# Graph attention layer: normalisation, edge-type mask, multi-head attention, output projection with residual

A Trainium2 kernel in Tile, and a series of changes to it. Each change is traced through the code, then its result is given.

The kernel normalises 384 rows, projects them with v, q, iv and k weight chunks in slots 0 to 31, and then runs a list of tasks for the iq and ik chunks, the attention and the output projection. Each weight is split into a high and a low plane on ScalarE and VectorE (the low planes of chunks 0 and 1 on GpSimd), and TensorE forms three products per pair into PSUM banks of tags `g`, `s` and `a`. GpSimd, VectorE and DMA build the edge mask by scattering into DRAM tables, and VectorE merges it into `ma`. In the last phase a small model picks the task with the earliest start among those whose dependencies have ended, takes TensorE tasks in the order of `pe`, and calls `fn()` on the spot, so picking order is program order. Data waits and slot releases follow from that program order.

## The inputs

The reference program's inputs, by name, type and shape:

~~~text
x: float32 [384, 1024]
src: int32 [6528]
dst: int32 [6528]
edge_type_5: int32 [6528]
L0_gnn_edge_type_weights: float32 [4]
L0_gnn_wq: float32 [1024, 1024]
L0_gnn_bq: float32 [1024]
L0_gnn_wk: float32 [1024, 1024]
L0_gnn_bk: float32 [1024]
L0_gnn_wv: float32 [1024, 1024]
L0_gnn_bv: float32 [1024]
L0_gnn_wiq: float32 [1024, 1024]
L0_gnn_biq: float32 [1024]
L0_gnn_wik: float32 [1024, 1024]
L0_gnn_bik: float32 [1024]
L0_gnn_wiv: float32 [1024, 1024]
L0_gnn_biv: float32 [1024]
L0_gnn_wo: float32 [1024, 1024]
L0_gnn_bo: float32 [1024]
~~~

## The kernel

This version passes the check below.

~~~python
from contextlib import ExitStack
import concourse.bass as bass
import concourse.tile as tile
from concourse import mybir
from concourse.masks import make_identity
from concourse._compat import with_exitstack
F32 = mybir.dt.float32
F32R = mybir.dt.float32r
I32 = mybir.dt.int32
F16 = mybir.dt.float16
PSC = 32768.0
LN_PSC = 10.397207708399179
BF16 = mybir.dt.bfloat16
AF = mybir.ActivationFunctionType
OP = mybir.AluOpType
AX = mybir.AxisListType
N, D, NT, KT, NP = 384, 1024, 3, 8, 8
E = 6528
EC = E // 128
CELLS = N * N
EPS = 1e-5
@with_exitstack
def gnn_kernel(ctx: ExitStack, tc: tile.TileContext, x, edges, erows, etw, wq, wk, wv, wiq, wik, wiv, wo,
               bcol, bo, out):
    nc = tc.nc
    const = ctx.enter_context(tc.tile_pool(name="const", bufs=1))
    big = ctx.enter_context(tc.tile_pool(name="big", bufs=1))
    wpool = ctx.enter_context(tc.tile_pool(name="wpool", bufs=4))
    work = ctx.enter_context(tc.tile_pool(name="work", bufs=2))
    psum = ctx.enter_context(tc.tile_pool(name="psum", bufs=2, space=bass.MemoryType.PSUM))
    dram = ctx.enter_context(tc.tile_pool(name="dram", bufs=1, space=bass.MemoryType.DRAM))
    ctx.enter_context(tc.manual_schedule())
    ACT, DVE, POOL, SP = nc.scalar, nc.vector, nc.gpsimd, nc.sync
    EB = 6
    NTAB, RNG = 3, EC // 3
    JI = [0, 1, 3, 5, 8, 11, 14, RNG]
    WARM = (20, 6, 0)
    PRE, RATE, RATE2, AVLAG = 11.3, 2.72, 2.72, 6
    ON_POOL = {(j, 1) for j in range(24)}
    SUMS = {w: 1 for w in range(5, 16)}
    SUMS.update({w: 1 + w % 2 for w in range(16, 24)})
    SUMS.update({w: 1 for w in range(24, 32)})
    SUMS[24] = 2
    DETECTS = (0, 3, 6, 2, 2, 2, 4, 4, 4, 2, 2, 2, 2, 2, 2, 2)
    def bank(tag):
        return psum.tile([128, 512], F32, tag=tag, name=tag, bufs={"g": 3, "a": 1, "s": 4}[tag])
    def gtile(tag):
        return big.tile([128, 2, KT, N], F32R, tag=tag, name=tag)
    chunks = [("v", m) for m in range(8)] + [("q", m) for m in range(8)]
    chunks += [("iv", k) for k in range(8)] + [("k", m) for m in range(8)]
    for p in range(8):
        chunks += [("iq", p), ("ik", p)]
    chunks += [("o", k) for k in range(8)]
    W = {"v": wv, "q": wq, "k": wk, "iq": wiq, "ik": wik, "iv": wiv, "o": wo}
    raw, whl = {}, {}
    NCH = len(chunks)
    def load(w):
        if w >= NCH:
            return
        n, m = chunks[w]
        raw[w] = wpool.tile([128, D], F32, tag="raw", name="raw", bufs=4)
        nc.sync.dma_start(raw[w], W[n][m])
    def scaled(w):
        return w > 33 or w == 32
    def weight_scale(w):
        n = chunks[w][0]
        if n in ("iq", "ik"):
            return u_g[n[1]] if scaled(w) else None
        return {"iv": u_iv, "o": u_o}.get(n)
    def planes_of(w):
        if chunks[w][0] not in ("iv", "o"):
            whl[w] = [wpool.tile([128, D], F32R, tag="whl", name="whl", bufs=8) for _ in range(2)]
        else:
            t = wpool.tile([128, 2, D], F16, tag="whl", name="whl", bufs=8)
            whl[w] = [t[:, 0, :], t[:, 1, :]]
    def split_hi(w, dve=False):
        if w >= NCH:
            return
        planes_of(w)
        sc = weight_scale(w)
        hi = whl[w][0]
        if sc is not None:
            if dve:
                nc.vector.tensor_scalar(hi, raw[w], sc, None, op0=OP.mult)
            else:
                nc.scalar.activation(hi, raw[w], AF.Copy, scale=sc)
        elif dve:
            nc.vector.tensor_copy(hi, raw[w])
        else:
            nc.scalar.activation(hi, raw[w], AF.Copy)
    def split_lo(w, eng=None):
        if w < NCH:
            hi, lo = whl[w]
            sc = weight_scale(w)
            if sc is not None:
                hi = hi.bitcast(F32) if chunks[w][0] in ("iq", "ik") else hi
                nc.vector.scalar_tensor_tensor(lo, raw[w], sc, hi, op0=OP.mult, op1=OP.subtract)
            else:
                (eng or nc.vector).tensor_tensor(lo, raw[w], hi.bitcast(F32), OP.subtract)
    scans = [("iv", m, 1) for m in range(8)] + [("iq", m, 2) for m in range(8)] + [("ik", m, 3) for m in range(8)]
    scans += [("o", m, 4) for m in range(8)]
    scan, nscan = [big.tile([128, 3, D], F32, tag="g5", name="scan")], [0, 0]
    def scan_load(n):
        for i in range(nscan[0], min(nscan[0] + n, nscan[1] + 3, 32)):
            SP.dma_start(scan[0][:, i % 3, :], W[scans[i][0]][scans[i][1]])
            nscan[0] = i + 1
    def scan_sum(n):
        for i in range(nscan[1], min(nscan[1] + n, nscan[0])):
            x, (_, m, j) = scan[0][:, i % 3, :], scans[i]
            ACT.activation(x, x, AF.Abs, accum_out=l1[:, j, m:m + 1])
            nscan[1] = i + 1
    def power(t, u, src):
        nc.vector.tensor_reduce(t, src, axis=AX.X, op=OP.max)
        nc.vector.tensor_scalar(t.bitcast(I32), t.bitcast(I32), 0x7F800000, None, op0=OP.bitwise_and)
        nc.vector.tensor_scalar(t, t, 1.0e-30, 2.0 ** -14, op0=OP.max, op1=OP.mult)
        nc.vector.reciprocal(u, t)
    def bound(i, t, u, tag="g"):
        ps = bank(tag)
        nc.tensor.matmul(ps[:, 0:8], ones.to_broadcast([128, 128]), l1h[:, i, 0:8], start=True, stop=True)
        power(t, u, ps[:, 0:8])
    def split(w, lo_eng=None):
        split_hi(w)
        split_lo(w, lo_eng)
    G3 = gtile("g3")
    xall = G3.bitcast(F32).rearrange("p a k n -> p (a k n)")
    xt = [xall[:, t * D:(t + 1) * D] for t in range(NT)]
    xn = [xall[:, (NT + t) * D:(NT + t + 1) * D] for t in range(NT)]
    ert = work.tile([128, N], F32, tag="e", name="er", bufs=EB)
    er = ert[:, :2 * EC].bitcast(I32)
    for t in range(NT):
        nc.sync.dma_start(xt[t], x[t * 128:(t + 1) * 128, :])
    nc.sync.dma_start(er, erows)
    load(0)
    ed = const.tile([128, 3 * EC], I32, name="ed")
    nc.sync.dma_start(ed, edges)
    load(1)
    bc = const.tile([128, 48], F32, name="bc")
    nc.sync.dma_start(bc, bcol)
    ew = const.tile([128, 4], F32, name="ew")
    nc.sync.dma_start(ew, etw.partition_broadcast(128))
    ident = const.tile([128, 128], F32, name="ident")
    make_identity(nc, ident)
    upper = const.tile([128, 128], F32, name="upper")
    small = const.tile([128, 48], F32, name="small")
    epsc, sq, dump = (small[:, c:c + 1] for c in range(3))
    w8, vmax = small[:, 4:16], small[:, 16:24]
    t_v, u_v, t_iv, u_iv, t_v2, u_v2, t_o, u_o, t_sum, u_sum, t_out = (small[:, c:c + 1] for c in range(24, 35))
    ones = small[:, 36:37].bitcast(BF16)[:, 0:1]
    bias_ao = small[:, 40:48]
    l1 = const.tile([128, 5, 9], F32, name="l1")
    l1h = l1.bitcast(BF16).rearrange("p a (c two) -> p a c two", two=2)[:, :, :, 1]
    nc.vector.memset(epsc, EPS / 4)
    nc.scalar.activation(sq, epsc, AF.Sqrt)
    edge = const.tile([128, 4, EC], F32, name="edge")
    key, cnt, val = (edge[:, c, :] for c in range(3))
    idx = edge[:, 3, :].bitcast(I32)
    tmpe = ed.bitcast(F32).rearrange("p (a c) -> p a c", a=3)
    tabs = [dram.tile([CELLS + 128, 1], F32, name=f"tab{g}") for g in range(NTAB)]
    ma = const.tile([128, NT, N], F32, name="ma")
    krow = dram.tile([EC, 128], F32, name="krow")
    zero = work.tile([128, N], F32, tag="e", name="zero", bufs=EB)
    mbt = {}
    def mask_consts():
        nc.gpsimd.memset(upper, 1.0)
        nc.gpsimd.memset(ones, 1.0)
        nc.gpsimd.affine_select(upper, upper, pattern=[[1, 128]], compare_op=OP.is_gt, fill=0.0, base=0,
                                channel_multiplier=-1)
        nc.gpsimd.iota(dump.bitcast(I32), pattern=[[0, 1]], base=CELLS, channel_multiplier=1)
        nc.gpsimd.tensor_copy(w8[:, 8:9], dump.bitcast(I32))
        nc.gpsimd.memset(zero, 0.0)
    def mask_fill():
        nc.gpsimd.memset(ma, -3.0e38)
        for j in range(NT):
            nc.gpsimd.tensor_scalar(ma[:, j, j * 128:(j + 1) * 128], ident, 3.0e38, -3.0e38, op0=OP.mult, op1=OP.add)
    def table_clear(g):
        nc.sync.dma_start(tabs[g][:CELLS, :].rearrange("(j p m) o -> p j (m o)", p=128, m=N),
                          zero[:, None, :].to_broadcast([128, NT, N]))
    def mask_floats():
        nc.gpsimd.tensor_copy(ed.bitcast(F32), ed)
    def mask_keys():
        nc.gpsimd.tensor_scalar(tmpe[:, 0, :], tmpe[:, 0, :], float(N), None, op0=OP.mult)
        nc.gpsimd.tensor_tensor(key, tmpe[:, 0, :], tmpe[:, 1, :], OP.add)
    def softplus_a():
        nc.vector.tensor_scalar(w8[:, 0:4], ew, 0.0, None, op0=OP.max)
        nc.vector.scalar_tensor_tensor(w8[:, 4:8], ew, -1.0, ew, op0=OP.mult, op1=OP.min)
    def softplus_b():
        nc.scalar.activation(w8[:, 4:8], w8[:, 4:8], AF.Exp)
        nc.scalar.activation(w8[:, 4:8], w8[:, 4:8], AF.Ln, bias=1.0)
        nc.scalar.activation(sq, epsc, AF.Exp)
    def softplus_c():
        nc.vector.tensor_tensor(w8[:, 4:8], w8[:, 4:8], w8[:, 0:4], OP.add)
        nc.vector.tensor_scalar(w8[:, 4:8], w8[:, 4:8], 8.0, 1.0e-37, op0=OP.mult, op1=OP.max)
    def mask_values():
        t, ty = tmpe[:, 0, :], tmpe[:, 2, :]
        nc.gpsimd.tensor_scalar(val, ty, 0.0, w8[:, 7:8], op0=OP.is_equal, op1=OP.mult)
        for i in range(4):
            nc.gpsimd.tensor_scalar(t, ty, float(i + 1), w8[:, 4 + i:5 + i], op0=OP.is_equal, op1=OP.mult)
            nc.gpsimd.tensor_tensor(val, val, t, OP.add)
    krt = work.tile([128, N], F32, tag="e", name="kr", bufs=EB)
    kf = ert[:, :2 * EC]
    def key_rows():
        nc.gpsimd.tensor_copy(kf, er)
        nc.gpsimd.tensor_scalar(kf[:, :EC], kf[:, :EC], float(N), None, op0=OP.mult)
        nc.gpsimd.tensor_tensor(krt[:, :EC], kf[:, :EC], kf[:, EC:], OP.add)
        nc.sync.dma_start(krow.rearrange("c j -> (c j)").rearrange("(p e) -> p e", p=128), krt[:, :EC])
    rows = {}
    PA = 6
    sc_order = [r * RNG + j for j in range(RNG) for r in range(NTAB)]
    def parts(g):
        return [(r * RNG + g * PA, min(r * RNG + (g + 1) * PA, (r + 1) * RNG)) for r in range(NTAB)]
    krv = {}
    def key_load(g, s):
        if s == 0:
            t = work.tile([128, 2, NT, N], F32, tag="pt", name="rows")
            krv[g] = t.rearrange("p a k n -> p (a k n)")
        c0, c1 = parts(g)[s]
        dst = krv[g][:, s * PA * 128:(s * PA + c1 - c0) * 128]
        for c in range(c0, c1):
            rows[c] = krv[g][:, (s * PA + c - c0) * 128:(s * PA + c - c0 + 1) * 128]
        nc.sync.dma_start(dst, krow[c0:c1, :].rearrange("c j -> (c j)").partition_broadcast(128))
    def mask_base():
        for j in range(NT):
            d = work.tile([128, N], F32, tag="e", name="d", bufs=EB)
            nc.gpsimd.tensor_tensor(d[:, :128], ident, w8[:, 7:8].to_broadcast([128, 128]), OP.mult)
            blk = ma[:, j, j * 128:(j + 1) * 128]
            nc.gpsimd.tensor_tensor(blk, blk, d[:, :128], OP.add)
    def mask_detect(c):
        junk = work.tile([128, 128], mybir.dt.bfloat16, tag="junk", name="junk", bufs=2)
        nc.vector.scalar_tensor_tensor(junk, rows[c], key[:, c:c + 1], upper,
                                       op0=OP.is_equal, op1=OP.mult, accum_out=cnt[:, c:c + 1])
    def mask_index(j0, j1):
        k, n, i, t0 = (a.rearrange("p (r j) -> p r j", r=NTAB)[:, :, j0:j1] for a in (key, cnt, idx, tmpe[:, 0, :]))
        nc.vector.scalar_tensor_tensor(t0, n, 2.0 * CELLS, k, op0=OP.mult, op1=OP.add)
        nc.vector.tensor_scalar(i, t0, w8[:, 8:9], None, op0=OP.min)
    def mask_scatter(i):
        c = sc_order[i]
        nc.gpsimd.indirect_dma_start(out=tabs[c // RNG],
                                     out_offset=bass.IndirectOffsetOnAxis(ap=idx[:, c:c + 1], axis=0),
                                     in_=val[:, c:c + 1], in_offset=None)
    def mask_load(g):
        assert nsc[0] == EC
        if g % 2 == 0:
            mbt["t"] = work.tile([128, 2, NT, N], F32, tag="pt", name="mbs")
        mbt[g] = mbt["t"][:, g % 2, :, :]
        nc.gpsimd.dma_start(mbt[g], tabs[g][:CELLS, :].rearrange("(j p m) o -> p j (m o)", p=128, m=N))
    def mask_select(g):
        nc.vector.copy_predicated(ma, mbt[g].bitcast(I32), mbt[g])
    hT = gtile("g1")
    lnt = work.tile([128, N], F32, tag="e", name="lnt", bufs=EB)
    var, negm, root, vq, inv, rstd = (lnt[:, c:c + NT] for c in (4, 8, 12, 16, 20, 24))
    var = lnt[:, 1:2 * NT:2]
    rrow = work.tile([128, N], F32, tag="rb", name="rrow", bufs=2)
    def ln_bn(t, h):
        nc.vector.bn_stats(lnt[:, 30 + 12 * t + 6 * h:36 + 12 * t + 6 * h], xt[t][:, h * 512:(h + 1) * 512])
    def ln_mean(t):
        nc.vector.bn_aggr(lnt[:, 2 * t:2 * t + 2],
                          lnt[:, 30 + 12 * t:42 + 12 * t].rearrange("p (a b) -> p a b", a=2))
        if t < 2:
            nc.scalar.mul(negm[:, t:t + 1], lnt[:, 2 * t:2 * t + 1], -1.0)
    def ln_root():
        nc.scalar.activation(root, var, AF.Sqrt, bias=epsc, scale=0.25)
        nc.scalar.activation(vq, var, AF.Identity, bias=epsc, scale=0.25)
    def ln_rstd():
        nc.vector.reciprocal(inv, root)
        nc.vector.tensor_tensor(inv, inv, vq, OP.mult)
        nc.vector.tensor_tensor(root, root, inv, OP.add)
        nc.vector.reciprocal(rstd, root)
    def ln_row():
        ps = bank("s")
        for t in range(NT):
            nc.tensor.transpose(ps[:, t * 128:(t + 1) * 128], rstd[:, t:t + 1].to_broadcast([128, 128]), ident)
        nc.scalar.activation(rrow, ps[:, :N], AF.Copy)
    def ln_sub(t, c0, c1, eng):
        src, dst = xt[t][:, c0:c1], xn[t][:, c0:c1]
        if eng is nc.scalar:
            nc.scalar.activation(dst, src, AF.Identity, bias=negm[:, t:t + 1])
        elif eng is nc.gpsimd:
            nc.gpsimd.tensor_tensor(dst, src, lnt[:, 2 * t:2 * t + 1].to_broadcast([128, c1 - c0]), OP.subtract)
        else:
            nc.vector.tensor_scalar(dst, src, lnt[:, 2 * t:2 * t + 1], None, op0=OP.subtract)
    def ln_transpose(t):
        pss = []
        for half in range(2):
            ps = bank("s" if t < 2 else "ga"[half])
            for j in range(4):
                k = half * 4 + j
                nc.tensor.transpose(ps[:, j * 128:(j + 1) * 128], xn[t][:, k * 128:(k + 1) * 128], ident)
            pss.append(ps)
        return pss
    def ln_hi(t, half, ps, eng=None):
        hi = hT[:, 0, half * 4:half * 4 + 4, t * 128:(t + 1) * 128]
        if eng is None:
            nc.scalar.activation(hi, ps.rearrange("p (k n) -> p k n", k=4), AF.Relu)
        else:
            eng.tensor_scalar(hi, ps.rearrange("p (k n) -> p k n", k=4), 0.0, None, op0=OP.max)
    def ln_lo(t, half, ps):
        hi = hT[:, 0, half * 4:half * 4 + 4, t * 128:(t + 1) * 128]
        lo = hT[:, 1, half * 4:half * 4 + 4, t * 128:(t + 1) * 128]
        nc.vector.scalar_tensor_tensor(lo, ps.rearrange("p (k n) -> p k n", k=4), 0.0, hi.bitcast(F32),
                                       op0=OP.max, op1=OP.subtract)
    def warm(n):
        for i in range(n):
            ps = bank("g")
            nc.tensor.transpose(ps[:, :128], ident, ident)
    mask_consts()
    warm(WARM[0])
    ln_bn(0, 0)
    ln_bn(0, 1)
    ln_mean(0)
    ln_sub(0, 0, 512, nc.scalar)
    ln_sub(0, 512, D, nc.gpsimd)
    p0 = ln_transpose(0)
    warm(WARM[1])
    ln_bn(1, 0)
    ln_bn(1, 1)
    ln_mean(1)
    ln_sub(1, 0, 512, nc.scalar)
    ln_sub(1, 512, D, nc.gpsimd)
    ln_hi(0, 0, p0[0])
    ln_hi(0, 1, p0[1])
    key_rows()
    load(2)
    load(3)
    for s in range(NTAB):
        key_load(0, s)
    ln_bn(2, 0)
    ln_bn(2, 1)
    ln_mean(2)
    ln_sub(2, 0, 512, nc.vector)
    ln_sub(2, 512, D, nc.vector)
    p1 = ln_transpose(1)
    warm(WARM[2])
    ln_hi(1, 0, p1[0])
    ln_hi(1, 1, p1[1])
    p2 = ln_transpose(2)
    planes_of(0)
    for c in (slice(0, 512), slice(512, D)):
        ACT.activation(whl[0][0][:, c], raw[0][:, c], AF.Copy)
    for c in (slice(0, 512), slice(512, D)):
        POOL.tensor_tensor(whl[0][1][:, c], raw[0][:, c], whl[0][0][:, c].bitcast(F32), OP.subtract)
    load(4)
    ln_hi(2, 0, p2[0], nc.vector)
    ln_hi(2, 1, p2[1])
    ln_root()
    ln_lo(0, 0, p0[0])
    ln_lo(1, 0, p1[0])
    ln_lo(2, 0, p2[0])
    ln_lo(0, 1, p0[1])
    ln_lo(1, 1, p1[1])
    ln_lo(2, 1, p2[1])
    ln_rstd()
    softplus_a()
    mask_floats()
    split(1, nc.gpsimd)
    split_hi(2)
    softplus_b()
    mask_keys()
    def mm3(ps, lhi, llo, rhi, rlo, first, last):
        nc.tensor.matmul(ps, lhi, rhi, start=first, stop=False)
        nc.tensor.matmul(ps, lhi, rlo, start=False, stop=False)
        nc.tensor.matmul(ps, llo, rhi, start=False, stop=last)
    def colmm(ps, w, src, k):
        hi, lo = whl[w]
        mm3(ps[:, :N], hi[:, k * 128:(k + 1) * 128], lo[:, k * 128:(k + 1) * 128],
            src[:, 0, k, :], src[:, 1, k, :], k == 0, k == KT - 1)
    def evac(ps, hi, lo, bias):
        nc.scalar.activation(hi, ps[:, :N], AF.Identity, bias=bias)
        nc.vector.scalar_tensor_tensor(lo, ps[:, :N], bias, hi.bitcast(F32), op0=OP.add, op1=OP.subtract)
    def evac_row(ps, hi, lo, bias, then=None):
        f = work.tile([128, N], F32, tag="e", name="f", bufs=EB)
        nc.vector.tensor_tensor(f, ps[:, :N], rrow, OP.mult)
        nc.scalar.activation(hi, f, AF.Identity, bias=bias)
        post.append(lambda: nc.vector.scalar_tensor_tensor(lo, f, bias, hi.bitcast(F32), op0=OP.add, op1=OP.subtract))
        if then:
            post.extend(then)
    def evac_v(ps, m, bias):
        f = work.tile([128, N], F32, tag="e", name="f", bufs=EB)
        nc.vector.tensor_tensor(f, ps[:, :N], rrow, OP.mult)
        nc.scalar.activation(vF[:, m, :], f, AF.Identity, bias=bias)
        nc.scalar.activation(f, vF[:, m, :], AF.Abs, accum_out=l1[:, 0, m:m + 1])
    def v_planes(k):
        if 0 <= k < KT:
            nc.scalar.activation(vT[:, 0, k, :], vF[:, k, :], AF.Copy, scale=u_v)
            post.append(lambda: nc.vector.scalar_tensor_tensor(vT[:, 1, k, :], vF[:, k, :], u_v, vT[:, 0, k, :],
                                                               op0=OP.mult, op1=OP.subtract))
    w = 0
    pend, post = [], []
    def flush(last=False):
        while pend:
            pend.pop(0)()
        while last and post:
            post.pop(0)()
    def slot_head(w):
        if w > 0:
            split_hi(w + 2)
        v_planes(w - 9)
        if w != 1:
            flush()
        scan_sum(SUMS.get(w, 0))
        split_lo(w + 2)
        while post:
            post.pop(0)()
        load(w + 5)
        if w >= 3:
            scan_load(3)
    def bounds(w):
        if w == 8:
            bound(0, t_v, u_v)
        if w == 13:
            bound(1, t_iv, u_iv)
    def proj(src, dst, bidx, extra=None):
        nonlocal w
        for m in range(8):
            slot_head(w)
            ps = bank("g")
            if w == 0:
                al = (0, N)
                for a, b, ks, (n0, n1) in ((0, 0, range(KT), (0, 256)), (0, 0, range(KT), (256, N)),
                                           (1, 0, range(4), al), (0, 1, range(4), al), (1, 0, range(4, KT), al),
                                           (0, 1, range(4, KT), al)):
                    for k in ks:
                        nc.tensor.matmul(ps[:, n0:n1], whl[0][a][:, k * 128:(k + 1) * 128], src[:, b, k, n0:n1],
                                         start=(a == b == k == n0 == 0), stop=(b == 1 and k == KT - 1))
            else:
                for k in range(KT):
                    colmm(ps, w, src, k)
                    if w == 1 and k == 3:
                        ln_row()
                        flush()
                    if k == 6:
                        bounds(w)
                    if w == 26 and k == 3:
                        v2_scale()
                    if w == 25 and k == 3:
                        x_turn("q")
                    if w == 26 and k == 6:
                        g_scale("q")
            if dst is None:
                pend.append(lambda ps=ps, m=m: evac_v(ps, m, bc[:, bidx * 8 + m:bidx * 8 + m + 1]))
            else:
                pend.append(lambda ps=ps, m=m: evac_row(ps, dst[:, 0, m, :], dst[:, 1, m, :],
                                                        bc[:, bidx * 8 + m:bidx * 8 + m + 1],
                                                        [lambda: x_max("k", m, dst)] + [lambda: x_top("k")] * (m == 7)
                                                        if bidx == 1 else None))
            if extra:
                extra(m)
            w += 1
    def extra_v(m):
        detect(m)
    def detect(s):
        if s == 0:
            softplus_c()
            mask_values()
        if s < NTAB:
            table_clear(s)
        if 3 <= s < 6:
            key_load(1, s - 3)
        if 9 <= s < 12:
            key_load(2, s - 9)
        detects(DETECTS[s])
        if s >= 3:
            scatters(2)
    nde = [0]
    def detects(n):
        for i in range(nde[0], min(EC, nde[0] + n)):
            mask_detect(sc_order[i])
            if i + 1 == NTAB * JI[1]:
                mask_index(JI.pop(0), JI[0])
            nde[0] = i + 1
    def extra_q(m):
        if m == 5:
            mask_fill()
        detect(8 + m)
    nsc = [0]
    def scatters(n):
        for _ in range(n):
            if nsc[0] < EC:
                mask_scatter(nsc[0])
                nsc[0] += 1
    g2 = gtile("g2").rearrange("p a k n -> p (a k n)")
    vF = g2.bitcast(F32)[:, 0:KT * N].rearrange("p (k n) -> p k n", k=KT)
    vT = g2.bitcast(F16)[:, 2 * KT * N:].rearrange("p (a k n) -> p a k n", a=2, k=KT)
    proj(hT, None, 2, extra_v)
    qT = gtile("g3")
    proj(hT, qT, 0, extra_q)
    cols = const.tile([128, 64], F32, name="cols")
    ncol = [0]
    def col(n=1):
        c = ncol[0]
        ncol[0] += n
        return cols[:, c:c + n]
    GI = {"q": 2, "k": 3}
    amax, top, t_g, u_g = ({n: col(w) for n in "qk"} for w in (8, 1, 1, 1))
    ba = {n: col(8) for n in "qk"}
    cc, nscale, smx, jk8 = col(), col(), col(), col(8)
    SMALL = 2.0 ** -10
    def x_max(n, k, src):
        DVE.tensor_reduce(amax[n][:, k:k + 1], src[:, 0, k, :].bitcast(F32), axis=AX.X, op=OP.max,
                          apply_absolute_value=True)
    def x_top(n):
        DVE.tensor_reduce(top[n], amax[n], axis=AX.X, op=OP.max)
    def x_turn(n):
        ps = bank("g" if n == "q" else "s")
        nc.tensor.transpose(ps[:, :128], top[n].to_broadcast([128, 128]), ident)
        DVE.tensor_reduce(top[n], ps[:, :128], axis=AX.X, op=OP.max)
    def bias_sums():
        for n in "qk":
            b = bc[:, 24:32] if n == "q" else bc[:, 32:40]
            ACT.activation(jk8, b, AF.Abs, accum_out=l1[:, GI[n], 8:9])
    def g_scale(n):
        ps = bank("g" if n == "q" else "s")
        nc.tensor.matmul(ps[:, 0:9], ones.to_broadcast([128, 128]), l1h[:, GI[n], :], start=True, stop=True)
        DVE.tensor_reduce(smx, ps[:, 0:8], axis=AX.X, op=OP.max)
        DVE.scalar_tensor_tensor(smx, smx, top[n], ps[:, 8:9], op0=OP.mult, op1=OP.add)
        DVE.tensor_scalar(t_g[n].bitcast(I32), smx.bitcast(I32), 0x7F800000, None, op0=OP.bitwise_and)
        DVE.tensor_scalar(t_g[n], t_g[n], SMALL, 2.0 ** -14, op0=OP.max, op1=OP.mult)
        DVE.reciprocal(u_g[n], t_g[n])
        DVE.tensor_scalar(ba[n], bc[:, 24:32] if n == "q" else bc[:, 32:40], u_g[n], None, op0=OP.mult)
    def common_scale():
        DVE.tensor_tensor(cc, u_g["q"], u_g["k"], OP.mult)
        DVE.reciprocal(nscale, cc)
        DVE.tensor_scalar(nscale, nscale, -0.125, None, op0=OP.mult)
    def mask_scale(j):
        DVE.tensor_scalar(ma[:, j, :], ma[:, j, :], cc, -3.0e38, op0=OP.mult, op1=OP.max)
    vhl = {}
    accs = [bank("ssssag"[i]) for i in range(6)]
    for k in range(8):
        slot_head(w)
        hi, lo = whl[w]
        for t in range(NT):
            for h in range(2):
                mm3(accs[t * 2 + h], vT[:, 0, k, t * 128:(t + 1) * 128], vT[:, 1, k, t * 128:(t + 1) * 128],
                    hi[:, h * 512:(h + 1) * 512], lo[:, h * 512:(h + 1) * 512], k == 0, k == KT - 1)
        bounds(w)
        detects(2)
        scatters(2)
        if k == 0:
            mask_base()
        x_max("q", k, qT)
        w += 1
    def v2_early():
        tv = work.tile([128, 512], F32, tag="tv", name="tv", bufs=1)
        nc.scalar.activation(tv, accs[5], AF.Copy)
        accs[5] = tv
    def v2_max(i):
        nc.vector.tensor_reduce(vmax[:, i:i + 1], accs[i], axis=AX.X, op=OP.max, apply_absolute_value=True)
    def v2_top():
        nc.vector.tensor_tensor(u_sum, u_v, u_iv, OP.mult)
        nc.vector.tensor_tensor(t_sum, t_v, t_iv, OP.mult)
        nc.vector.tensor_scalar(bias_ao, bc[:, 40:48], u_sum, None, op0=OP.mult)
        nc.vector.tensor_reduce(vmax[:, 6:7], bias_ao, axis=AX.X, op=OP.max, apply_absolute_value=True)
        nc.vector.tensor_reduce(t_v2, vmax[:, 0:7], axis=AX.X, op=OP.max)
    def v2_scale():
        ps = bank("g")
        nc.tensor.transpose(ps[:, :128], t_v2.to_broadcast([128, 128]), ident)
        power(t_v2, u_v2, ps[:, :128])
        nc.vector.tensor_scalar(bias_ao, bias_ao, u_v2, 0.5, op0=OP.mult, op1=OP.mult)
        nc.vector.scalar_tensor_tensor(t_out, t_v2, 2.0, t_sum, op0=OP.mult, op1=OP.mult)
    def v2_evac(i):
        t, h = divmod(i, 2)
        hi, lo = (vhl["t"][:, t, h * 8:h * 8 + 8, s, :] for s in range(2))
        a = accs[i].rearrange("p (a b) -> p a b", a=8)
        nc.scalar.activation(hi, a, AF.Copy, scale=u_v2)
        post.append(lambda: nc.vector.scalar_tensor_tensor(lo, a, u_v2, hi, op0=OP.mult, op1=OP.subtract))
    def extra_k(m):
        if m == 0:
            pend.extend((lambda i=i: v2_max(i)) for i in (3, 4))
            pend.append(v2_top)
        if m == 2:
            vhl["t"] = big.tile([128, NT, 2 * NP, 2, 64], F16, tag="g4", name="vhl")
        if 2 <= m < 5:
            pend.extend((lambda i=i: v2_evac(i)) for i in ((5, 0), (1, 2), (3, 4))[m - 2])
        scatters(2)
        if m >= 5:
            mask_load(m - 5)
    v2_early()
    for i in (5, 0, 1, 2):
        v2_max(i)
    kT = gtile("g2")
    x_top("q")
    bias_sums()
    proj(hT, kT, 1, extra_k)
    flush(True)
    g1 = gtile("g1").rearrange("p a k n -> p (a k n)")
    aoT = g1.bitcast(F16)[:, :2 * KT * N].rearrange("p (a k n) -> p a k n", a=2, k=KT)
    res = g1.bitcast(F32)[:, KT * N:].rearrange("p (a n) -> p a n", a=NT)
    xb = [res[:, t, :] for t in range(NT)]
    bob = scan[0][:, 2, :]
    W0, WO, J = w, NCH - 8, 24
    qk2, gps, oacc, ptv = {}, {}, {}, []
    sps, es, sts, pls, avs, sums, rb = {}, {}, {}, {}, {}, {}, {}
    rrd = dram.tile([8, 2 * N], F32, name="rrd")
    TERMS = ((0, 0), (1, 0), (0, 1))
    OT = [(0, 0, 512), (0, 512, D), (1, 0, 512), (1, 512, D), (2, 0, 512), (2, 512, 768), (2, 768, D)]
    tasks = {}
    def task(name, eng, dur, fn, deps=(), lag=0.2):
        tasks[name] = (eng, dur, fn, [d for d in deps if d in tasks], lag)
    def pt_setup():
        for _ in range(2):
            f = work.tile([128, 2 * NT * N], F32, tag="pt", name="pt").bitcast(F16)
            ptv.extend(f[:, j * 6 * N:(j + 1) * 6 * N].rearrange("p (c n) -> p c n", c=6) for j in range(2))
    def chunk_mm(c, k):
        if k == 0:
            gps[c] = bank("g")
        colmm(gps[c], c, qT if chunks[c][0] == "iq" else kT, k)
    def qk_hi(c):
        n, p = chunks[c]
        g = n[1]
        t = qk2[g, p] = work.tile([128, 2, N], F16, tag=g + "2", name=g + "2", bufs=3)
        if scaled(c):
            ACT.activation(t[:, 0, :], gps[c][:, :N], AF.Identity, bias=ba[g][:, p:p + 1])
        else:
            f = fq[c] = work.tile([128, N], F32, tag="f", name="f", bufs=2)
            ACT.activation(f, gps[c][:, :N], AF.Identity, bias=ba[g][:, p:p + 1], scale=u_g[g])
            ACT.activation(t[:, 0, :], f, AF.Copy)
    fq = {}
    def qk_lo(c):
        n, p = chunks[c]
        t = qk2[n[1], p]
        ps = gps.pop(c)
        if scaled(c):
            DVE.scalar_tensor_tensor(t[:, 1, :], ps[:, :N], ba[n[1]][:, p:p + 1], t[:, 0, :],
                                     op0=OP.add, op1=OP.subtract)
        else:
            DVE.tensor_tensor(t[:, 1, :], fq[c], t[:, 0, :], OP.subtract)
    def do_S(j):
        p, t = divmod(j, 3)
        q, k = qk2["q", p], qk2["k", p]
        sps[j] = [bank("s"), bank("s")]
        for i, (a, b) in enumerate(((0, 0), (0, 1), (1, 0))):
            for o in range(2):
                r = slice(o * 64, o * 64 + 64)
                nc.tensor.matmul(sps[j][o][:, :N], q[r, a, t * 128:(t + 1) * 128], k[r, b, :],
                                 start=(i == 0), stop=(i == 2))
    def do_ttr(j, o):
        if o == 0:
            sts[j] = work.tile([128, 2], F32, tag="st", name="st", bufs=5)
            es[j] = {}
            if j % 3 == 0:
                sums[j // 3] = work.tile([128, 12], F32, tag="sm", name="sm", bufs=3)
        es[j][o] = work.tile([128, N], F32, tag="e", name="e", bufs=EB)
        DVE.tensor_tensor_reduce(es[j][o], sps[j][o][:, :N], ma[:, j % 3, :], nscale, 3.0e38, OP.add, OP.min,
                                 sts[j][:, o:o + 1])
        if o == 1:
            DVE.tensor_scalar(sts[j], sts[j], LN_PSC, None, op0=OP.add)
    def do_exp(j, o):
        p, t = divmod(j, 3)
        c = 3 * o + t
        ACT.activation(es[j][o], es[j][o], AF.Exp, bias=sts[j][:, o:o + 1], scale=-1.0, accum_out=sums[p][:, c:c + 1])
    def do_hi(j, o):
        pls[j, o] = work.tile([128, 2, N], F16, tag="pp", name="pp", bufs=PB)
        ACT.activation(pls[j, o][:, 0, :], es[j][o], AF.Copy)
    def do_lo(j, o, eng):
        eng.tensor_tensor(pls[j, o][:, 1, :], es[j][o], pls[j, o][:, 0, :], OP.subtract)
    def do_turn(j, o):
        p, t = divmod(j, 3)
        SP.dma_start_transpose(ptv[(2 * p + o) % 4][:, :, t * 128:(t + 1) * 128],
                               pls.pop((j, o)).rearrange("p a n -> p (a n)"))
    def do_row(p):
        SP.dma_start(rrd[p].rearrange("(c p) -> p c", p=128), sums[p][:, 6:12])
        t = rb[p] = work.tile([128, N], F32, tag="rb", name="rb", bufs=2)
        for o in range(2):
            SP.dma_start(t[o * 64:o * 64 + 64, :], rrd[p, o * N:(o + 1) * N].partition_broadcast(64))
    def do_av(p):
        ps = avs[p] = bank("a")
        for k in range(3):
            for j, (sv, sp) in enumerate(TERMS):
                for o in range(2):
                    h = 2 * p + o
                    nc.tensor.matmul(ps[o * 64:o * 64 + 64, :N], vhl["t"][:, k, h, sv, :], ptv[h % 4][:, 3 * sp + k, :],
                                     start=(k == 0 and j == 0), stop=(k == 2 and j == 2))
    def ao_f(p):
        DVE.scalar_tensor_tensor(rb[p], avs.pop(p)[:, :N], 0.5, rb[p], op0=OP.mult, op1=OP.mult)
    def ao_hi(p):
        ACT.activation(aoT[:, 0, p, :], rb[p], AF.Identity, bias=bias_ao[:, p:p + 1])
    def ao_lo(p):
        DVE.scalar_tensor_tensor(aoT[:, 1, p, :], rb.pop(p), bias_ao[:, p:p + 1], aoT[:, 0, p, :],
                                 op0=OP.add, op1=OP.subtract)
    def omm(a, k):
        t, c0, c1 = OT[a]
        if k == 0:
            oacc[a] = bank("g" if a < 3 else "s")
        hh, ll = (z[:, c0:c1] for z in whl[WO + k])
        mm3(oacc[a][:, :c1 - c0], aoT[:, 0, k, t * 128:(t + 1) * 128], aoT[:, 1, k, t * 128:(t + 1) * 128],
            hh, ll, k == 0, k == KT - 1)
    def finish(a):
        t, c0, c1 = OT[a]
        y = xb[t][:, c0:c1]
        DVE.scalar_tensor_tensor(y, oacc[a][:, :c1 - c0], t_out, y, op0=OP.mult, op1=OP.add)
        SP.dma_start(out[t * 128:(t + 1) * 128, c0:c1], y)
    def residual(i):
        t, h = divmod(i, 2)
        c = slice(h * 512, h * 512 + 512)
        POOL.tensor_tensor(xb[t][:, c], xb[t][:, c], bob[:, c], OP.add)
    def out_bound():
        bound(4, t_o, u_o, "a")
        DVE.tensor_tensor(t_out, t_out, t_o, OP.mult)
    def k_scale():
        g_scale("k")
        common_scale()
    PB = 6
    freed, tiles = {}, []
    for c in range(W0 - 4, NCH):
        tiles += [c] * (1 if c >= WO else 2)
    for c in range(W0, NCH):
        i = tiles.index(c) + (c < WO) - 8
        freed[c] = tiles[i] if i >= 0 else -1
    def planes_tasks(c):
        if c >= W0 + 5:
            task(("load", c), "SP", 0.1, lambda: load(c), [("lo", c - 4), ("load", c - 1)], 3.5)
        if c >= W0 + 2:
            task(("hi", c), "ACT", 0.95 if c < WO else 1.04, lambda: split_hi(c),
                 [("load", c), ("hi", c - 1), ("mm", freed[c], KT - 1), "g_k"])
            task(("lo", c), "DVE", 1.2, lambda: split_lo(c), [("hi", c)])
    task("sel0", "DVE", 1.27, lambda: mask_select(0))
    task("x_k", "PE", 0.3, lambda: x_turn("k"), (), 0.6)
    task("g_k", "PE", 0.1, k_scale, ["x_k"], 2.4)
    task("g_kd", "DVE", 2.0, lambda: None, ["x_k"])
    task("sel1", "DVE", 1.27, lambda: mask_select(1), ["sel0"])
    task("sel2", "DVE", 1.27, lambda: mask_select(2), ["sel1"])
    for t in range(NT):
        task(("ms", t), "DVE", 0.33, lambda t=t: mask_scale(t), ["sel2", "g_k"])
    task("pt", "SP", 0.0, pt_setup, ["sel2"])
    for t in range(NT):
        task(("xb", t), "SP", 0.1, lambda t=t: SP.dma_start(xb[t], x[t * 128:(t + 1) * 128, :]), (), 3)
    task("bob", "SP", 0.1, lambda: SP.dma_start(bob, bo.partition_broadcast(128)), (), 3)
    for p in range(8):
        for n in ("iq", "ik"):
            c = W0 + 2 * p + (n == "ik")
            planes_tasks(c)
            for k in range(KT):
                task(("mm", c, k), "PE", 0.51, lambda c=c, k=k: chunk_mm(c, k), [("lo", c), ("qlo", c - 3)] if k == 0 else [])
            task(("qhi", c), "ACT", 0.56 if scaled(c) else 0.97, lambda c=c: qk_hi(c),
                 [("mm", c, 7), "g_k" if n == "ik" else "", ("S", 3 * p - 7)])
            task(("qlo", c), "DVE", 0.53, lambda c=c: qk_lo(c), [("qhi", c)])
        for j in range(3 * p, 3 * p + 3):
            t = j % 3
            task(("S", j), "PE", 0.56, lambda j=j: do_S(j),
                 [("qlo", W0 + 2 * p), ("qlo", W0 + 2 * p + 1), ("ttr", j - 2, 0), ("ttr", j - 2, 1)])
            for o in range(2):
                task(("ttr", j, o), "DVE", 0.54 + 0.1 * o, lambda j=j, o=o: do_ttr(j, o),
                     [("S", j), ("lo", j - 3, o), ("ms", j), ("ttr", j, 0) if o else "", ("row", p - 3)])
            for o in range(2):
                task(("exp", j, o), "ACT", 0.6, lambda j=j, o=o: do_exp(j, o), [("ttr", j, 1)])
                task(("ehi", j, o), "ACT", 0.41, lambda j=j, o=o: do_hi(j, o),
                     [("exp", j, o)] + [("turn", j - 3, a) for a in range(2)])
                e = POOL if (j, o) in ON_POOL else DVE
                task(("lo", j, o), "POOL" if e is POOL else "DVE", 1.0 if e is POOL else 0.55,
                     lambda j=j, o=o, e=e: do_lo(j, o, e), [("ehi", j, o)])
                task(("turn", j, o), "SP", 0.7, lambda j=j, o=o: do_turn(j, o), [("lo", j, o), ("av", p - 2), "pt"], 2.0)
        task(("rec", p), "DVE", 0.11, lambda p=p: DVE.reciprocal(sums[p][:, 6:12], sums[p][:, 0:6]),
             [("exp", j, o) for j in range(3 * p, 3 * p + 3) for o in range(2)])
        task(("row", p), "SP", 0.3, lambda p=p: do_row(p), [("rec", p), ("aolo", p - 2)], 6.0)
        if p == 0:
            task("ob", "PE", 0.1, out_bound)
        task(("av", p), "PE", 1.66, lambda p=p: do_av(p),
             [("turn", j, o) for j in range(3 * p, 3 * p + 3) for o in range(2)] + [("aof", p - 1), "ob"])
        task(("aof", p), "DVE", 0.5, lambda p=p: ao_f(p), [("av", p), ("row", p)])
        task(("aohi", p), "ACT", 0.5, lambda p=p: ao_hi(p), [("aof", p)])
        task(("aolo", p), "DVE", 0.53, lambda p=p: ao_lo(p), [("aohi", p)])
    for i in range(6):
        task(("res", i), "POOL", 1.2, lambda i=i: residual(i), [("xb", i // 2), "bob", ("lo", 20, 1)])
    for k in range(8):
        planes_tasks(WO + k)
        for a in range(7):
            task(("o", a, k), "PE", 0.64 if a < 5 else 0.32, lambda a=a, k=k: omm(a, k),
                 [("lo", WO + k), ("aolo", k)] + ([("qlo", WO - 3 + a)] if a < 3 else [("ttr", J - 1 - (a < 5), a % 2)] if k == 0 else []))
            if k == 7:
                task(("fin", a), "DVE", 0.6, lambda a=a: finish(a), [("o", a, 7), ("res", 2 * OT[a][0] + (a > 4) + (a in (1, 3)))], 2.0)
    stream = [("mm", c, k) for c in range(W0, WO) for k in range(KT)]
    stream += [("o", a, k) for k in range(6) for a in range(3)]
    stream += [("o", a, k) for k in range(6) for a in range(3, 7)] + [("o", a, 6) for a in range(7)]
    first = int(PRE / 0.51)
    pe, cr = stream[:first], 0.0
    pe.insert(9, "x_k")
    pe.insert(13, "g_k")
    stream = stream[first:]
    for j in range(J + AVLAG + 1):
        if j < J:
            pe.append(("S", j))
        for half in range(2):
            cr += RATE / 2 if j < J else RATE2 / 2
            while cr > 0 and stream:
                cr -= tasks[stream[0]][1]
                pe.append(stream.pop(0))
            if half == 0 and j == 5:
                pe.append("ob")
            if half == 0 and j >= AVLAG and (j - AVLAG) % 3 == 0 and (j - AVLAG) // 3 < 8:
                pe.append(("av", (j - AVLAG) // 3))
    pe += stream + [("o", a, 7) for a in range(7)]
    at, now = {}, 0.0
    for n in pe:
        at[n] = now
        now += tasks[n][1]
    users = {n: [] for n in tasks}
    for n, t in tasks.items():
        for d in t[3]:
            users[d].append(n)
    due = {}
    def needed(n):
        if n not in due:
            eng, dur, _, _, lag = tasks[n]
            d = min([needed(u) for u in users[n]], default=now) - dur - lag
            due[n] = min(d, at.get(n, d))
        return due[n]
    import sys
    sys.setrecursionlimit(10000)
    end, free, left = {}, dict.fromkeys(("PE", "ACT", "DVE", "POOL", "SP"), 0.0), dict(tasks)
    while left:
        best = None
        for n, (eng, dur, _, deps, lag) in left.items():
            if eng == "PE" and n != pe[0]:
                continue
            if all(d in end for d in deps):
                start = max([free[eng]] + [end[d] for d in deps])
                key = (start, needed(n))
                if best is None or key < best[0]:
                    best = key, n
        (start, _), n = best
        eng, dur, fn, _, lag = left.pop(n)
        free[eng] = start + dur
        end[n] = start + dur + lag
        if eng == "PE":
            pe.pop(0)
        fn()
def kernel(x, src, dst, edge_type_5, L0_gnn_edge_type_weights, L0_gnn_wq, L0_gnn_bq, L0_gnn_wk, L0_gnn_bk,
           L0_gnn_wv, L0_gnn_bv, L0_gnn_wiq, L0_gnn_biq, L0_gnn_wik, L0_gnn_bik, L0_gnn_wiv, L0_gnn_biv,
           L0_gnn_wo, L0_gnn_bo):
    import numpy as np
    import concourse.bacc as bacc
    from concourse.bass_utils import run_bass_kernel_spmd
    def rows(w):
        return np.ascontiguousarray(np.asarray(w).reshape(8, 128, 8, 128).transpose(0, 3, 2, 1)).reshape(8, 128, 1024)
    def cols(w):
        return np.ascontiguousarray(np.asarray(w).T).reshape(8, 128, 1024)
    ins = {
        "x": np.asarray(x),
        "edges": np.ascontiguousarray(np.concatenate(
            [np.asarray(a).reshape(EC, 128).T for a in (src, dst, edge_type_5)], axis=1)),
        "erows": np.ascontiguousarray(np.concatenate([np.asarray(a).reshape(128, EC) for a in (src, dst)], axis=1)),
        "etw": np.asarray(L0_gnn_edge_type_weights),
        "wq": rows(L0_gnn_wq), "wk": rows(L0_gnn_wk), "wv": rows(L0_gnn_wv),
        "wiq": rows(L0_gnn_wiq), "wik": rows(L0_gnn_wik),
        "wiv": cols(L0_gnn_wiv), "wo": cols(L0_gnn_wo),
        "bcol": np.ascontiguousarray(np.concatenate(
            [np.asarray(b).reshape(8, 128).T for b in (L0_gnn_bq, L0_gnn_bk, L0_gnn_bv, L0_gnn_biq, L0_gnn_bik, L0_gnn_biv)],
            axis=1)),
        "bo": np.asarray(L0_gnn_bo),
    }
    nc = bacc.Bacc("TRN2", target_bir_lowering=False, num_devices=1)
    arrays, args = {}, []
    for name, a in ins.items():
        arrays[f"in_{name}_dram"] = a
        args.append(nc.dram_tensor(f"in_{name}_dram", a.shape, mybir.dt.from_np(a.dtype), kind="ExternalInput").ap())
    args.append(nc.dram_tensor("out_0_dram", (N, D), F32, kind="ExternalOutput").ap())
    with tile.TileContext(nc) as tc:
        gnn_kernel(tc, *args)
    r = run_bass_kernel_spmd(nc, [arrays], core_ids=[0])
    return r.results[0]["out_0_dram"]
~~~

## The check

Each version is built for the chip and then run in the instruction-level simulator with its race detector on. The run must end, and the outputs must be finite and agree with the reference within bounds. A version can fail by a data race (a PSUM bank conflict among them), a semaphore race, a deadlock, NaN or inf, wrong values, a read of memory that it has not written, or a refusal by the build. The simulator fills memory that was never written with NaN and refuses most reads of bytes that still belong to an earlier tile. Tile gives a tile its slot at its first write; tiles of one tag take their slots in the order in which the code first writes them, while other ready work may be reordered; a deadlock over slots is found when the kernel is built.

## Change 1, to the kernel above

~~~diff
--- before.py
+++ after.py
@@ -500,7 +500,7 @@
     def x_top(n):
         DVE.tensor_reduce(top[n], amax[n], axis=AX.X, op=OP.max)
     def x_turn(n):
-        ps = bank("g" if n == "q" else "s")
+        ps = bank("s")
         nc.tensor.transpose(ps[:, :128], top[n].to_broadcast([128, 128]), ident)
         DVE.tensor_reduce(top[n], ps[:, :128], axis=AX.X, op=OP.max)
     def bias_sums():
@@ -710,7 +710,7 @@
             task(("load", c), "SP", 0.1, lambda: load(c), [("lo", c - 4), ("load", c - 1)], 3.5)
         if c >= W0 + 2:
             task(("hi", c), "ACT", 0.95 if c < WO else 1.04, lambda: split_hi(c),
-                 [("load", c), ("hi", c - 1), ("mm", freed[c], KT - 1), "g_k"])
+                 [("load", c), ("hi", c - 1), ("mm", freed[c], KT - 1)])
             task(("lo", c), "DVE", 1.2, lambda: split_lo(c), [("hi", c)])
     task("sel0", "DVE", 1.27, lambda: mask_select(0))
     task("x_k", "PE", 0.3, lambda: x_turn("k"), (), 0.6)
~~~

The change takes the PSUM bank of `x_turn("q")` from tag `s` instead of `g`, and removes `"g_k"` from the dependencies of every `("hi", c)` task. Two things are to be checked: whether an `s` slot held by `accs` can be released without work queued behind the `x_turn("q")` transpose, and whether `u_g["k"]` is written by `k_scale` before an `ik` `split_hi` reads it.

Tag `s` has 4 banks, and `accs[0]` to `accs[3]` hold all four. Their last readers are the `v2_evac` calls that `extra_k(2)` to `extra_k(4)` put on `pend`, so these are emitted in `slot_head(27)` to `slot_head(29)`. `x_turn("q")` is emitted at `w == 25`, `k == 3`, and its transpose needs a fifth `s` bank.

Each `v2_evac` scales by `u_v2`. `power` writes that from the transpose in `v2_scale`, emitted at `w == 26`, behind `x_turn("q")` on TensorE, where `tc.manual_schedule()` keeps the program order. The first transpose waits for a bank, the bank for `v2_evac`, `v2_evac` for `u_v2`, and `u_v2` for a transpose behind the first one. No bank of the four comes free.

The lost `"g_k"` is a second fault: `("hi", 35)` starts at 1.15 and `"g_k"` at 6.42, so `split_hi(35)` reads `u_g["k"]` unwritten. The circle is met first, because slots are settled while the kernel is built and these unwritten bytes only show in the simulator.

Verdict: it deadlocks.

Result: the version deadlocked.

~~~text
DeadlockException: Deadlock detected!
Tile s_1479 (needed by I-1480, InstMatmult from kernel.py::504) is waiting for a slot of tag 's' (without tag= or offset=, a tile's tag is its name) of pool 'psum' (bufs=4); all of that tag's slots are held by s_1084, s_1085, s_1086, s_1087.
If the tiles on a line above must be live at the same time, raise bufs= for their tag or give some of them another tag.
  line 856, in kernel: with tile.TileContext(nc) as tc:
~~~

## Change 2, to the kernel above

~~~diff
--- before.py
+++ after.py
@@ -710,7 +710,7 @@
             task(("load", c), "SP", 0.1, lambda: load(c), [("lo", c - 4), ("load", c - 1)], 3.5)
         if c >= W0 + 2:
             task(("hi", c), "ACT", 0.95 if c < WO else 1.04, lambda: split_hi(c),
-                 [("load", c), ("hi", c - 1), ("mm", freed[c], KT - 1), "g_k"])
+                 [("load", c), ("hi", c - 1), ("mm", freed[c], KT - 1)])
             task(("lo", c), "DVE", 1.2, lambda: split_lo(c), [("hi", c)])
     task("sel0", "DVE", 1.27, lambda: mask_select(0))
     task("x_k", "PE", 0.3, lambda: x_turn("k"), (), 0.6)
~~~

The change removes `"g_k"` from the dependencies of every `("hi", c)` task, leaving the load, the previous `hi` and the matmul that frees the planes. Two things are to be checked: whether `k_scale` is still emitted before an `ik` chunk's `split_hi` reads `u_g["k"]`, and whether `u_g["q"]` is already written when the first `iq` chunk's `split_hi` reads it.

`u_g["k"]` is one column of `cols`, and only `g_scale("k")`, called by `k_scale` in task `"g_k"`, writes it. `("hi", 34)` has no dependency left: `load` tasks begin at chunk 37, and `freed[34]` is 30, which has no `mm` task. It runs on ACT from 0 and ends, with 0.95 and the 0.2 lag, at 1.15. `("hi", 35)` keeps only `("hi", 34)`, since `freed[35]` is 31, so it starts at 1.15.

`"g_k"` stands at index 13 of `pe`, behind twelve `mm` tasks of 0.51 and `"x_k"` of 0.3, so it starts at 6.42. The loop takes the smaller start, and `split_hi(35)` is emitted with `scale=sc` on a column that no emitted instruction has written. There is no writer to wait for, so the activation reads unwritten bytes of `cols`. A chip would scale those planes by whatever stood there.

`u_g["q"]` is written by `g_scale("q")` at `w == 26`, ahead of `split_hi(32)` in `slot_head(30)`, so the second place holds.

Verdict: it reads memory that it has not written, or goes out of bounds.

Result: the version read memory that it had not written, or went out of bounds.

~~~text
RuntimeError: Attempt to read data for sbuf tensor cols_1083 (id: 139) accessed memory that's uninitialized
~~~

## Change 3, to the kernel above

~~~diff
--- before.py
+++ after.py
@@ -710,7 +710,7 @@
             task(("load", c), "SP", 0.1, lambda: load(c), [("lo", c - 4), ("load", c - 1)], 3.5)
         if c >= W0 + 2:
             task(("hi", c), "ACT", 0.95 if c < WO else 1.04, lambda: split_hi(c),
-                 [("load", c), ("hi", c - 1), ("mm", freed[c], KT - 1), "g_k"])
+                 [("load", c), ("hi", c - 1), ("mm", freed[c], KT - 1), "g_k" if chunks[c][0] == "ik" else ""])
             task(("lo", c), "DVE", 1.2, lambda: split_lo(c), [("hi", c)])
     task("sel0", "DVE", 1.27, lambda: mask_select(0))
     task("x_k", "PE", 0.3, lambda: x_turn("k"), (), 0.6)
@@ -729,14 +729,14 @@
             c = W0 + 2 * p + (n == "ik")
             planes_tasks(c)
             for k in range(KT):
-                task(("mm", c, k), "PE", 0.51, lambda c=c, k=k: chunk_mm(c, k), [("lo", c), ("qlo", c - 3)] if k == 0 else [])
+                task(("mm", c, k), "PE", 0.51, lambda c=c, k=k: chunk_mm(c, k), [("lo", c), ("qlo", c - 3), ("mm", c - 1, 7)] if k == 0 else [("mm", c, k - 1)])
             task(("qhi", c), "ACT", 0.56 if scaled(c) else 0.97, lambda c=c: qk_hi(c),
                  [("mm", c, 7), "g_k" if n == "ik" else "", ("S", 3 * p - 7)])
             task(("qlo", c), "DVE", 0.53, lambda c=c: qk_lo(c), [("qhi", c)])
         for j in range(3 * p, 3 * p + 3):
             t = j % 3
             task(("S", j), "PE", 0.56, lambda j=j: do_S(j),
-                 [("qlo", W0 + 2 * p), ("qlo", W0 + 2 * p + 1), ("ttr", j - 2, 0), ("ttr", j - 2, 1)])
+                 [("qlo", W0 + 2 * p), ("qlo", W0 + 2 * p + 1), ("ttr", j - 2, 0), ("ttr", j - 2, 1), ("S", j - 1)])
             for o in range(2):
                 task(("ttr", j, o), "DVE", 0.54 + 0.1 * o, lambda j=j, o=o: do_ttr(j, o),
                      [("S", j), ("lo", j - 3, o), ("ms", j), ("ttr", j, 0) if o else "", ("row", p - 3)])
@@ -754,7 +754,7 @@
         if p == 0:
             task("ob", "PE", 0.1, out_bound)
         task(("av", p), "PE", 1.66, lambda p=p: do_av(p),
-             [("turn", j, o) for j in range(3 * p, 3 * p + 3) for o in range(2)] + [("aof", p - 1), "ob"])
+             [("turn", j, o) for j in range(3 * p, 3 * p + 3) for o in range(2)] + [("aof", p - 1), "ob", ("av", p - 1)])
         task(("aof", p), "DVE", 0.5, lambda p=p: ao_f(p), [("av", p), ("row", p)])
         task(("aohi", p), "ACT", 0.5, lambda p=p: ao_hi(p), [("aof", p)])
         task(("aolo", p), "DVE", 0.53, lambda p=p: ao_lo(p), [("aohi", p)])
@@ -764,7 +764,7 @@
         planes_tasks(WO + k)
         for a in range(7):
             task(("o", a, k), "PE", 0.64 if a < 5 else 0.32, lambda a=a, k=k: omm(a, k),
-                 [("lo", WO + k), ("aolo", k)] + ([("qlo", WO - 3 + a)] if a < 3 else [("ttr", J - 1 - (a < 5), a % 2)] if k == 0 else []))
+                 [("lo", WO + k), ("aolo", k), ("o", a, 0)] + [("o", a, i) for i in range(7) if k == 7] + ([("qlo", WO - 3 + a)] if a < 3 else [("ttr", J - 1 - (a < 5), a % 2)] if k == 0 else []))
             if k == 7:
                 task(("fin", a), "DVE", 0.6, lambda a=a: finish(a), [("o", a, 7), ("res", 2 * OT[a][0] + (a > 4) + (a in (1, 3)))], 2.0)
     stream = [("mm", c, k) for c in range(W0, WO) for k in range(KT)]
@@ -809,20 +809,16 @@
     while left:
         best = None
         for n, (eng, dur, _, deps, lag) in left.items():
-            if eng == "PE" and n != pe[0]:
-                continue
             if all(d in end for d in deps):
                 start = max([free[eng]] + [end[d] for d in deps])
-                key = (start, needed(n))
+                key = (start, at[n] if eng == "PE" else needed(n))
                 if best is None or key < best[0]:
                     best = key, n
         (start, _), n = best
         eng, dur, fn, _, lag = left.pop(n)
         free[eng] = start + dur
         end[n] = start + dur + lag
-        if eng == "PE":
-            pe.pop(0)
-        fn()
+        fn(); print('TASK',n,eng,round(start,2),round(start+dur,2))
 def kernel(x, src, dst, edge_type_5, L0_gnn_edge_type_weights, L0_gnn_wq, L0_gnn_bq, L0_gnn_wk, L0_gnn_bk,
            L0_gnn_wv, L0_gnn_bv, L0_gnn_wiq, L0_gnn_biq, L0_gnn_wik, L0_gnn_bik, L0_gnn_wiv, L0_gnn_biv,
            L0_gnn_wo, L0_gnn_bo):
~~~

The change keeps `"g_k"` only for `ik` chunks' `hi` tasks, picks PE tasks by readiness and then `at[n]`, adds PE ordering dependencies, and prints each task. Two things are to be checked: whether the added dependencies keep every `gps` and `oacc` group's opening matmul first and closing matmul last, and whether the new first-write order on tags `g`, `s` and `a` lets every slot be released.

`("mm", c, k)` names `("mm", c, k - 1)`, and `("mm", c, 0)` names `("mm", c - 1, 7)`, so the 128 `mm` tasks form one chain: k 0 creates `gps[c]`, k 7 closes it. Each `("o", a, k)` from k 1 names `("o", a, 0)`, and k 7 names k 0 to 6; at k 0 the self-reference falls to `if d in tasks`. Only k 1 to 6 can change places. By the Trainium skill's PSUM page a matmul without `first_mm` adds where the bit is set, so both kinds of group stay whole.

Tag `g` has 3 banks: `("mm", c, 0)` waits for `("qlo", c - 3)` and `("o", a, 0)`, a < 3, for `("qlo", 45 + a)`, three chains with one unread bank each. Tag `s` has 4: `S` j takes two after both `ttr` of j - 2, and outputs 3 to 6 each wait for one `ttr` of 22 or 23. `"x_k"` and `"g_k"` read theirs inside the task. On `a`, `av` waits for `"ob"` and the previous `aof`. Every first write therefore finds a bank whose last reader is already emitted. The `hi` tasks that lose `"g_k"` read `u_g["q"]`, written at `w == 26`, or `u_o`, written in `"ob"`: that task has no dependency, so it fills the lag behind `("mm", 32, 1)` at 1.32, while `("hi", 48)` waits for `("mm", 44, 7)`.

Verdict: it passes the check.

Result: the version passed the check.

## Change 4, to the kernel above

~~~diff
--- before.py
+++ after.py
@@ -710,7 +710,7 @@
             task(("load", c), "SP", 0.1, lambda: load(c), [("lo", c - 4), ("load", c - 1)], 3.5)
         if c >= W0 + 2:
             task(("hi", c), "ACT", 0.95 if c < WO else 1.04, lambda: split_hi(c),
-                 [("load", c), ("hi", c - 1), ("mm", freed[c], KT - 1), "g_k"])
+                 [("load", c), ("hi", c - 1), ("mm", freed[c], KT - 1), "g_k" if chunks[c][0] == "ik" else ""])
             task(("lo", c), "DVE", 1.2, lambda: split_lo(c), [("hi", c)])
     task("sel0", "DVE", 1.27, lambda: mask_select(0))
     task("x_k", "PE", 0.3, lambda: x_turn("k"), (), 0.6)
~~~

The change keeps `"g_k"` as a dependency of `("hi", c)` only for `ik` chunks, so `iq` chunks no longer name it. Two things are to be checked: whether `u_g["q"]` is written before the first `iq` `split_hi` and `split_lo` read it, and whether the `whl` planes that an earlier `split_hi` takes can be released by matmuls already emitted.

`g_scale("q")` runs at `w == 26`, `k == 6`, and its `DVE.reciprocal(u_g[n], t_g[n])` writes `u_g["q"]`. The first iq chunk is 32, and `slot_head(30)` emits its `split_hi` and `split_lo`, four slots later. Chunk 34 comes from the task loop, which starts after `proj(hT, kT, 1, extra_k)` has returned. The writer is emitted first, so both readers wait for it. `("hi", 35)` still names `"g_k"`, and every later `hi` names `("hi", c - 1)`, so only `("hi", 34)` loses the wait.

Tag `whl` has 8 slots, and chunks 30 to 33 own them with two planes each when the task loop starts. `planes_of(34)` needs two, and `freed[34]` is 30. The 24 matmuls that read chunk 30 were emitted by `proj` at `w == 30` and wait on nothing emitted after them, so its planes come free without `("hi", 34)`. Its input `raw[34]` was loaded in `slot_head(29)`. `("hi", 36)` still waits for `("mm", 32, 7)`, which is the last reader of the planes it replaces.

Verdict: it passes the check.

Result: the version passed the check.

## Change 5, on top of change 3

~~~diff
--- before.py
+++ after.py
@@ -710,7 +710,7 @@
             task(("load", c), "SP", 0.1, lambda: load(c), [("lo", c - 4), ("load", c - 1)], 3.5)
         if c >= W0 + 2:
             task(("hi", c), "ACT", 0.95 if c < WO else 1.04, lambda: split_hi(c),
-                 [("load", c), ("hi", c - 1), ("mm", freed[c], KT - 1), "g_k" if chunks[c][0] == "ik" else ""])
+                 [("load", c), ("hi", c - 1), ("mm", freed[c], KT - 1), "g_k"])
             task(("lo", c), "DVE", 1.2, lambda: split_lo(c), [("hi", c)])
     task("sel0", "DVE", 1.27, lambda: mask_select(0))
     task("x_k", "PE", 0.3, lambda: x_turn("k"), (), 0.6)
@@ -818,7 +818,9 @@
         eng, dur, fn, _, lag = left.pop(n)
         free[eng] = start + dur
         end[n] = start + dur + lag
-        fn(); print('TASK',n,eng,round(start,2),round(start+dur,2))
+        if eng == "PE":
+            pe.pop(0)
+        fn()
 def kernel(x, src, dst, edge_type_5, L0_gnn_edge_type_weights, L0_gnn_wq, L0_gnn_bq, L0_gnn_wk, L0_gnn_bk,
            L0_gnn_wv, L0_gnn_bv, L0_gnn_wiq, L0_gnn_biq, L0_gnn_wik, L0_gnn_bik, L0_gnn_wiv, L0_gnn_biv,
            L0_gnn_wo, L0_gnn_bo):
~~~

The change restores `"g_k"` as a dependency of every `("hi", c)` task, replaces the print with `pe.pop(0)` after each PE task, and keeps the readiness-based PE choice. Two things are to be checked: whether every PE task still becomes ready, with its slots on tags `g`, `s` and `a` releasable in emitted order, and whether `pe` holds one entry for each PE task popped.

`task` keeps only names already in `tasks`, so every dependency points to a task defined earlier and none can form a circle. `"g_k"` names `"x_k"`, which names nothing, so the name restored on each `hi` waits for no `hi`. Every PE task becomes ready. On `g`, 3 banks, `("mm", c, 0)` follows `("qlo", c - 3)`, and outputs 0 to 2 follow `qlo` of 45, 46 and 47. On `s`, 4 banks, `S` j follows both `ttr` of j - 2, and outputs 3 to 6 follow the four `ttr` of 22 and 23. On `a`, 1 bank, `av` follows `"ob"` and the previous `aof`. Each claim has its releasing reader emitted ahead of it.

`pe` holds 128 `mm`, 24 `S`, 8 `av` (j 6, 9, up to 27), 56 `o` (18 + 24 + 7 in `stream`, 7 appended) and `"x_k"`, `"g_k"`, `"ob"`: 219 entries. `tasks` holds the same 219 on PE, so no pop meets an empty list. `at` is filled before the loop, and no choice reads `pe`, so a popped entry that differs from the picked task changes nothing.

Verdict: it passes the check.

Result: the version passed the check.
